# Start-up of the first two row blocks in the three-product graph layer (work split between the Scalar, Vector and Pool engines), and the split point of the last output span

A Trainium2 kernel in raw Bass, reviewed for correctness before it was run.

## The reference

~~~python
import numpy as np
import jax
import jax.numpy as jnp
def _softmax(x, axis=-1):
    return jax.nn.softmax(x, axis=axis)
def _gelu(x):
    return jax.nn.gelu(x, approximate=True)
def _silu(x):
    return jax.nn.silu(x)
def _sigmoid(x):
    return jax.nn.sigmoid(x)
def _layernorm(x, axis=-1, eps=1e-05):
    m = jnp.mean(x, axis=axis, keepdims=True)
    v = jnp.var(x, axis=axis, keepdims=True)
    return (x - m) / jnp.sqrt(v + eps)
def _scatter_add(tgt, idx, src, axis=0):
    return tgt.at[idx].add(src)
def _segment_sum(src, seg, n):
    return jax.ops.segment_sum(src, seg, n)
kernel_name = 'mk_adj_preln_d1_adj_r2_f6f162'
def setup_inputs(seed: int=0):
    np.random.seed(seed)
    _w = jnp.asarray
    def _rec_inputs():
        import jax
        import jax.numpy as jnp
        _gk = jax.random.key(seed)
        x = 7.22e-05 + 1 * jax.random.normal(jax.random.fold_in(_gk, 1), (1354, 512), jnp.float32)
        _a = jax.random.bernoulli(jax.random.fold_in(_gk, 2), 0.00295421, (1354, 1354))
        _a = jnp.logical_or(_a, jnp.swapaxes(_a, -1, -2))
        _a = jnp.logical_or(_a, jnp.eye(1354, dtype=bool))
        _af = _a.astype(jnp.float32)
        _d = jnp.maximum(_af.sum(-1), 1.0) ** (-0.5)
        _af = _af * _d[..., :, None] * _d[..., None, :]
        adj = _af
        return (x, adj)
    x, adj = _rec_inputs()
    def _L0_gnn_setup():
        import jax, jax.numpy as jnp
        import numpy as np
        N = 4096
        D = 512
        def adjacent_mat(adj):
            adj = adj + jnp.eye(adj.shape[0], dtype=adj.dtype)
            deg = jnp.sum(adj, axis=1)
            dinv = jnp.where(deg > 0, deg ** (-0.5), 0.0).astype(adj.dtype)
            return dinv[:, None] * adj * dinv[None, :]
        key = jax.random.key(seed)
        k1, k2 = jax.random.split(key)
        x = jax.random.normal(k1, (N, D), dtype=jnp.float32)
        Coefficient2 = 1e-08 * jnp.ones((N, N), dtype=jnp.float32)
        A = jax.random.uniform(k2, (N, N), dtype=jnp.float32)
        return {'x': x, 'Coefficient2': Coefficient2, 'A': A}
    _L0_gnn_all = _L0_gnn_setup()
    _L0_gnn_in = {k: v for k, v in _L0_gnn_all.items() if k in ()}
    del _L0_gnn_all
    return {'x': x, 'adj': adj}
def reference(x, adj):
    import jax
    import jax.numpy as jnp
    def _L0_gnn_ref(x, Coefficient2, A):
        import jax, jax.numpy as jnp
        import numpy as np
        N = 4096
        D = 512
        def adjacent_mat(adj):
            adj = adj + jnp.eye(adj.shape[0], dtype=adj.dtype)
            deg = jnp.sum(adj, axis=1)
            dinv = jnp.where(deg > 0, deg ** (-0.5), 0.0).astype(adj.dtype)
            return dinv[:, None] * adj * dinv[None, :]
        A_c = jax.lax.stop_gradient(A)
        adj = adjacent_mat((A_c + A_c.T) * 0.5)
        y = Coefficient2 @ adj
        y = y @ x
        return y
    h = jnp.maximum(_layernorm(x, axis=-1), 0.0)
    x = x + _L0_gnn_ref(h, adj, adj)
    return x
_drawn_inputs = setup_inputs
def setup_inputs(seed=0):
    import zlib
    import numpy as np
    out = dict(_drawn_inputs(seed))
    spreads = {}
    factors = {}
    for name, (base, spread) in spreads.items():
        noise = np.random.default_rng([zlib.crc32(name.encode()), seed]).standard_normal(out[name].shape)
        drawn = base * np.exp(spread * noise) if base else spread * noise
        out[name] = jnp.asarray(drawn.astype(out[name].dtype))
    for name, factor in factors.items():
        out[name] = (out[name] * factor).astype(out[name].dtype)
    return out
~~~

## The kernel before

This version passed the check below.

~~~python
import concourse.bass as bass
from concourse import mybir
from contextlib import ExitStack
P = 128
def graph_layer(nc: bass.Bass, x: bass.AP, A: bass.AP, AT_in: bass.AP, x_t: bass.AP, out_t: bass.AP):
    f32 = mybir.dt.float32
    f32r = mybir.dt.float32r
    ALU = mybir.AluOpType
    ACT = mybir.ActivationFunctionType
    D, N = out_t.shape
    NB = -(-N // P)
    FULL = NB - 1
    TAIL = N - FULL * P
    DUP = P - TAIL
    MIX = 3 * TAIL - P
    YROWS = A.shape[0] - NB * P
    X, Y = FULL, NB
    LO = 8
    LOC = LO * P
    HIC = N - LOC
    SECOND = [*range(LO, NB - 2), NB - 1, NB - 2]
    DB = D // P
    PIECE = 468
    PER_SLOT = 3
    SPANS = [(c0, min(PIECE, N - c0)) for c0 in range(0, N, PIECE)]
    K_SPLIT = 6
    AROWS = 6
    XBUFS = 3
    SLOTS = 3
    WARM = (14, 4, 3, 3)
    BY_KIND = 5
    HALF = D // 2
    EPS = 1e-5
    TINY = 1.1754943508222875e-38
    FIRST_CUTS = ((0, 832), (832, N))
    def rows_of(b):
        return YROWS if b == Y else P
    def cols_of(i):
        return TAIL if i == NB - 1 else P
    ctx = ExitStack()
    with ctx:
        def sb(name, shape, dt):
            return ctx.enter_context(nc.sbuf_tensor(name, shape, dt))
        def sem(name):
            return ctx.enter_context(nc.semaphore(name))
        def next_offset():
            return -(-nc.sbuf_base // 32) * 32
        def at(name, shape, dt, offset):
            return nc.alloc_sbuf_tensor_at(name, shape, dt, offset=offset)
        z_at = next_offset()
        sb("zone_z", [P, NB * 2 * D], f32)
        g_at = next_offset()
        sb("zone_g", [P, NB * 2 * D], f32)
        S = at("S", [P, AROWS, N], f32, z_at)
        x_at = z_at + -(-AROWS * N * 4 // 32) * 32
        x_in = at("x_in", [P, XBUFS, D], f32, x_at)
        xr = at("xr", [P, XBUFS, D], f32, x_at + XBUFS * D * 4)
        z = at("z", [P, NB, 2, D], f32r, z_at)
        g = at("g", [P, NB, 2, D], f32r, g_at)
        x_res = at("x_res", [P, DB, N], f32, g_at)
        y_out = at("y_out", [P, DB, N], f32, g_at + DB * N * 4)
        AT = sb("AT", [P, NB + 1, N], f32)
        S_hi = sb("S_hi", [P, NB + 1, HIC], f32)
        ring = sb("ring", [P, SLOTS, 2, NB * P], f32r)
        rest_tail = sb("rest_tail", [P, D], f32r)
        eye2 = sb("eye2", [P, P], f32)
        eye2_x = sb("eye2_x", [P, TAIL], f32)
        eye2_y = sb("eye2_y", [P, TAIL], f32)
        minus_rests = sb("minus_rests", [P, 1], f32)
        dup_rows = sb("dup_rows", [P, 1], f32)
        head_sign = sb("head_sign", [P, 1], f32)
        neg_half = sb("neg_half", [P, 2], f32)
        x_sum = sb("x_sum", [P, NB + 1], f32)
        minus_mean = sb("minus_mean", [P, NB + 1], f32)
        squares = sb("squares", [P, NB + 1], f32)
        positive = sb("positive", [P, NB + 1], f32)
        row_sum = sb("row_sum", [P, NB + 1, 2], f32)
        base = sb("base", [P, NB + 1, 2], f32)
        power = sb("power", [P, NB + 1, 2], f32)
        d_scale = sb("d_scale", [P, NB], f32)
        g_scale = sb("g_scale", [P, NB + 1], f32)
        bank = [ctx.enter_context(nc.psum_tensor(f"bank{b}", [P, D], f32)) for b in range(8)]
        load_first = [sem(f"load_first{j}") for j in range(len(FIRST_CUTS))]
        load_first_turned = [sem(f"load_first_turned{j}") for j in range(len(FIRST_CUTS))]
        load_row = [sem(f"load_row{b}") for b in range(1, NB + 1)]
        load_turned_row = [sem(f"load_turned_row{b}") for b in range(1, NB + 1)]
        load_x = [sem(f"load_x{b}") for b in range(NB + 1)]
        res_done = sem("res_done")
        tail_z_done = sem("tail_z_done")
        out_done = sem("out_done")
        warm_ready = sem("warm_ready")
        zeroed = sem("zeroed")
        eye_ready = sem("eye_ready")
        tail_eyes_ready = sem("tail_eyes_ready")
        masks_set = sem("masks_set")
        masks_ready = sem("masks_ready")
        first_diag_added = sem("first_diag_added")
        diag_added = sem("diag_added")
        row_summed = sem("row_summed")
        degree_ready = sem("degree_ready")
        x_summed = sem("x_summed")
        mean_ready = sem("mean_ready")
        squares_ready = sem("squares_ready")
        var_ready = sem("var_ready")
        power_ready = sem("power_ready")
        positive_ready = sem("positive_ready")
        d_ready = sem("d_ready")
        scale_ready = sem("scale_ready")
        xr_ready = sem("xr_ready")
        g_head = sem("g_head")
        first_g_right = sem("first_g_right")
        g_scaled = sem("g_scaled")
        g_ready = sem("g_ready")
        first_hi_copied = sem("first_hi_copied")
        heads = sem("heads")
        rests = sem("rests")
        chunk_used = sem("chunk_used")
        bank_done = sem("bank_done")
        z_head = sem("z_head")
        drained = sem("drained")
        piece_used = sem("piece_used")
        out_ready = sem("out_ready")
        C_SECOND = FULL + 1
        C_THIRD = C_SECOND + len(SECOND)
        PIECES = PER_SLOT * SLOTS
        NPIECES = len(SPANS) * NB
        def wait_slot(engine, c):
            before = c - SLOTS
            if before == FULL:
                engine.wait_ge(bank_done, LO)
            elif before >= 0:
                engine.wait_ge(chunk_used, before + 1 if before < FULL else before)
        def column(c):
            i = SECOND[c - C_SECOND]
            return (i - LO) * P, cols_of(i)
        def piece(q):
            span, k = divmod(q, NB)
            c0, w = SPANS[span]
            slot = (C_SECOND + q // PER_SLOT) % SLOTS
            at_col = q % PER_SLOT * 2 * PIECE
            both = ring.rearrange("p s t c -> p s (t c)")[:, slot, at_col:at_col + 2 * PIECE]
            return k, c0, w, both.rearrange("p (t c) -> p t c", t=2)
        def out_bank(span, j):
            return bank[4 * ((span + 1) % 2) + j][:, 0:SPANS[span][1]]
        def wait_piece_free(engine, q):
            if q < PIECES:
                engine.wait_ge(chunk_used, C_SECOND + q // PER_SLOT)
                return
            span, k = divmod(q - PIECES, NB)
            if k == FULL:
                engine.wait_ge(out_ready, (span + 1) * DB)
            else:
                engine.wait_ge(piece_used, span * FULL + k + 1)
        block = ctx.enter_context(nc.Block())
        @block.sync
        def _(sp):
            def fetch_x(b):
                r = rows_of(b)
                if b >= XBUFS:
                    sp.wait_ge(xr_ready, b - XBUFS + 1)
                sp.dma_start(x_in[0:r, b % XBUFS, :], x[b * P:b * P + r, :]).then_inc(load_x[b], 16)
            fetch_x(0)
            for j, (c0, c1) in enumerate(FIRST_CUTS):
                sp.dma_start(AT[:, 0, c0:c1], AT_in[0:P, c0:c1]).then_inc(load_first_turned[j], 16)
            for b in range(1, NB + 1):
                r = rows_of(b)
                fetch_x(b)
                if b >= AROWS:
                    sp.wait_ge(rests, b - AROWS + 1)
                    sp.wait_ge(first_hi_copied, 1)
                sp.dma_start(S[0:r, b % AROWS, :], A[b * P:b * P + r, :]).then_inc(load_row[b - 1], 16)
                sp.dma_start(AT[0:r, b, :], AT_in[b * P:b * P + r, :]).then_inc(load_turned_row[b - 1], 16)
            sp.wait_ge(drained, LO + SECOND.index(NB - 1) + 1)
            sp.dma_start(z[TAIL:P, X, 0, :].bitcast(f32), rest_tail[0:DUP, :].bitcast(f32)).then_inc(tail_z_done, 16)
            sp.dma_start(z[TAIL:MIX, X, 1, :].bitcast(f32),
                         rest_tail[DUP:TAIL, :].bitcast(f32)).then_inc(tail_z_done, 16)
            sp.wait_ge(chunk_used, C_THIRD - 1)
            sp.dma_start(x_res[:, :, :], x_t.rearrange("(j p) n -> p j n", p=P)).then_inc(res_done, 16)
            for c, (c0, w) in enumerate(SPANS):
                for j in range(DB):
                    sp.wait_ge(drained, NB + c * DB + j + 1)
                    sp.dma_start(out_t[j * P:(j + 1) * P, c0:c0 + w], y_out[:, j, c0:c0 + w]).then_inc(out_done, 16)
            sp.wait_ge(out_done, len(SPANS) * DB * 16)
        @block.gpsimd
        def _(pool):
            nc.gpsimd.memset(eye2[:], 0.0).then_inc(zeroed, 1)
            nc.gpsimd.memset(neg_half[:], -0.5)
            pool.wait_ge(zeroed, 1)
            nc.gpsimd.affine_select(out=eye2[:], in_=eye2[:], compare_op=ALU.not_equal, fill=2.0, base=0,
                                    pattern=[[-1, P]], channel_multiplier=1).then_inc(eye_ready, 1)
            def add_diagonal(b):
                r = rows_of(b)
                pool.wait_ge(load_row[b - 1], 16)
                if b < FULL:
                    blocks, eye = S[:, b % AROWS, b * P:(b + 1) * P], eye2[:, :]
                else:
                    pool.wait_ge(tail_eyes_ready, 4)
                    blocks, eye = S[0:r, b % AROWS, FULL * P:N], (eye2_x if b == X else eye2_y)[0:r, :]
                nc.gpsimd.tensor_tensor(blocks, blocks, eye, ALU.add).then_inc(diag_added, 1)
            def powers(b):
                r = rows_of(b)
                pool.wait_ge(squares_ready, b + 1)
                nc.gpsimd.tensor_scalar(base[0:r, b, 0:1], squares[0:r, b:b + 1], 1.0 / D, EPS,
                                        ALU.mult, ALU.add).then_inc(var_ready, 1)
                pool.wait_ge(var_ready, b + 1)
                pool.wait_ge(degree_ready, b + 1)
                nc.gpsimd.tensor_tensor(power[0:r, b, :], base[0:r, b, :], neg_half[0:r, :],
                                        ALU.pow).then_inc(power_ready, 1)
            def tail_masks():
                nc.gpsimd.memset(eye2_x[:], 0.0).then_inc(masks_set, 1)
                nc.gpsimd.memset(eye2_y[:], 0.0).then_inc(masks_set, 1)
                nc.gpsimd.memset(minus_rests[:], -1.0).then_inc(masks_set, 1)
                nc.gpsimd.memset(dup_rows[:], 1.0).then_inc(masks_set, 1)
                nc.gpsimd.memset(head_sign[:], -1.0).then_inc(masks_set, 1)
                pool.wait_ge(masks_set, 5)
                nc.gpsimd.affine_select(out=eye2_x[:], in_=eye2_x[:], compare_op=ALU.not_equal, fill=2.0, base=0,
                                        pattern=[[-1, TAIL]], channel_multiplier=1).then_inc(tail_eyes_ready, 1)
                nc.gpsimd.affine_select(out=eye2_y[:], in_=eye2_y[:], compare_op=ALU.not_equal, fill=2.0, base=0,
                                        pattern=[[-1, TAIL]], channel_multiplier=1).then_inc(tail_eyes_ready, 1)
                nc.gpsimd.affine_select(out=minus_rests[:], in_=minus_rests[:], compare_op=ALU.is_gt, fill=0.0,
                                        base=TAIL, pattern=[[0, 1]], channel_multiplier=-1).then_inc(masks_ready, 1)
                nc.gpsimd.affine_select(out=dup_rows[:], in_=dup_rows[:], compare_op=ALU.is_ge, fill=0.0,
                                        base=-TAIL, pattern=[[0, 1]], channel_multiplier=1).then_inc(masks_ready, 1)
                nc.gpsimd.affine_select(out=head_sign[:], in_=head_sign[:], compare_op=ALU.is_ge, fill=1.0,
                                        base=-TAIL, pattern=[[0, 1]], channel_multiplier=1).then_inc(masks_ready, 1)
                pool.wait_ge(tail_eyes_ready, 2)
                nc.gpsimd.affine_select(out=eye2_x[:], in_=eye2_x[:], compare_op=ALU.not_equal, fill=2.0, base=-TAIL,
                                        pattern=[[-1, TAIL]], channel_multiplier=1).then_inc(tail_eyes_ready, 1)
                nc.gpsimd.affine_select(out=eye2_y[:, DUP:TAIL], in_=eye2_y[:, DUP:TAIL], compare_op=ALU.not_equal,
                                        fill=2.0, base=-TAIL, pattern=[[-1, TAIL - DUP]],
                                        channel_multiplier=1).then_inc(tail_eyes_ready, 1)
            tail_masks()
            pool.wait_ge(eye_ready, 1)
            for b in range(NB + 1):
                powers(b)
                if b < NB:
                    add_diagonal(b + 1)
        @block.scalar
        def _(act):
            def x_moments(b):
                r = rows_of(b)
                if b >= XBUFS:
                    act.wait_ge(g_ready, b - XBUFS + 1)
                act.wait_ge(load_x[b], 16)
                nc.scalar.activation(xr[0:r, b % XBUFS, :], x_in[0:r, b % XBUFS, :], ACT.Copy,
                                     accum_out=x_sum[0:r, b:b + 1]).then_inc(x_summed, 1)
                act.wait_ge(x_summed, b + 1)
                nc.scalar.mul(minus_mean[0:r, b:b + 1], x_sum[0:r, b:b + 1], -1.0 / D).then_inc(mean_ready, 1)
            def x_centre(b):
                r = rows_of(b)
                act.wait_ge(mean_ready, b + 1)
                nc.scalar.activation(xr[0:r, b % XBUFS, :], x_in[0:r, b % XBUFS, :], ACT.Square,
                                     bias=minus_mean[0:r, b:b + 1],
                                     accum_out=squares[0:r, b:b + 1]).then_inc(squares_ready, 1)
                act.wait_ge(squares_ready, b + 1)
                nc.scalar.activation(xr[0:r, b % XBUFS, :], x_in[0:r, b % XBUFS, :], ACT.Relu,
                                     bias=minus_mean[0:r, b:b + 1]).then_inc(xr_ready, 1)
            def head_row(k):
                wait_slot(act, k)
                act.wait_ge(row_summed, 2 * k + 1 if k > 0 else 2)
                nc.scalar.copy(ring[:, k % SLOTS, 0, 0:LOC], S[:, k % AROWS, 0:LOC]).then_inc(heads, 1)
            def copy_first_hi():
                act.wait_ge(row_summed, 2)
                nc.scalar.copy(S_hi[:, 0, :], S[:, 0, LOC:N]).then_inc(first_hi_copied, 1)
            def scale_g(b):
                r = rows_of(b)
                act.wait_ge(scale_ready, b + 1)
                act.wait_ge(xr_ready, b + 1)
                w = HALF if b == 0 else D
                nc.scalar.activation(g[0:r, min(b, FULL), b - min(b, FULL), 0:w], xr[0:r, b % XBUFS, 0:w], ACT.Copy,
                                     scale=g_scale[0:r, b:b + 1]).then_inc(g_head, 1)
            def head_column(c):
                c0, cols = column(c)
                wait_slot(act, c)
                v = ring[:, c % SLOTS, 0, :].rearrange("p (k c) -> p k c", c=P)
                nc.scalar.copy(v[:, :, 0:cols], S_hi[:, 0:NB, c0:c0 + cols]).then_inc(heads, 1)
            def head_piece(q):
                k, c0, w, both = piece(q)
                wait_piece_free(act, q)
                nc.scalar.copy(both[:, 0, 0:w], AT[:, k, c0:c0 + w]).then_inc(heads, 1)
            def z_evac(i, src):
                r = cols_of(i)
                for part in (0,) if i < FULL else (0, 1):
                    nc.scalar.activation(z[0:r, i, part, :], src[0:r, :], ACT.Copy,
                                         scale=d_scale[0:r, i:i + 1]).then_inc(z_head, 1)
            for j, (c0, c1) in enumerate(FIRST_CUTS):
                act.dma_start(S[:, 0, c0:c1], A[0:P, c0:c1]).then_inc(load_first[j], 16)
            x_moments(0)
            x_centre(0)
            head_row(0)
            scale_g(0)
            x_moments(1)
            x_centre(1)
            copy_first_hi()
            head_row(1)
            scale_g(1)
            x_moments(2)
            x_centre(2)
            for n in range(2, FULL):
                head_row(n)
                x_moments(n + 1)
                scale_g(n)
                x_centre(n + 1)
            head_row(X)
            x_moments(Y)
            x_centre(Y)
            scale_g(X)
            scale_g(Y)
            act.wait_ge(row_summed, 2 * NB + 2)
            head_column(C_SECOND)
            head_column(C_SECOND + 1)
            act.wait_ge(rests, FULL + 1)
            act.wait_ge(g_ready, NB + 1)
            act.wait_ge(d_ready, NB)
            for i in range(LO):
                act.wait_ge(bank_done, i + 1)
                z_evac(i, bank[i])
            head_column(C_SECOND + 2)
            for s, i in enumerate(SECOND):
                act.wait_ge(chunk_used, C_SECOND + s)
                z_evac(i, bank[s])
                for q in range(s * PER_SLOT, (s + 1) * PER_SLOT):
                    head_piece(q)
            for q in range(PIECES, NPIECES):
                head_piece(q)
        @block.vector
        def _(dve):
            def add_first_rows():
                dve.wait_ge(load_first[0], 16)
                dve.wait_ge(eye_ready, 1)
                nc.vector.tensor_tensor(S[:, 0, 0:P], S[:, 0, 0:P], eye2[:, :], ALU.add).then_inc(first_diag_added, 1)
                dve.wait_ge(first_diag_added, 1)
                for j, (c0, c1) in enumerate(FIRST_CUTS):
                    dve.wait_ge(load_first[j], 16)
                    dve.wait_ge(load_first_turned[j], 16)
                    nc.vector.scalar_tensor_tensor(out=S[:, 0, c0:c1], in0=S[:, 0, c0:c1], scalar=1.0,
                                                   in1=AT[:, 0, c0:c1], op0=ALU.mult, op1=ALU.add,
                                                   accum_out=row_sum[:, 0, j:j + 1]).then_inc(row_summed, 1)
            def add_rows(b):
                r = rows_of(b)
                dve.wait_ge(load_turned_row[b - 1], 16)
                dve.wait_ge(diag_added, b)
                nc.vector.scalar_tensor_tensor(out=S[0:r, b % AROWS, 0:LOC], in0=S[0:r, b % AROWS, 0:LOC], scalar=1.0,
                                               in1=AT[0:r, b, 0:LOC], op0=ALU.mult, op1=ALU.add,
                                               accum_out=row_sum[0:r, b, 0:1]).then_inc(row_summed, 1)
                nc.vector.scalar_tensor_tensor(out=S_hi[0:r, b, :], in0=S[0:r, b % AROWS, LOC:N], scalar=1.0,
                                               in1=AT[0:r, b, LOC:N], op0=ALU.mult, op1=ALU.add,
                                               accum_out=row_sum[0:r, b, 1:2]).then_inc(row_summed, 1)
            def degree(b):
                r = rows_of(b)
                dve.wait_ge(row_summed, 2 * b + 2)
                nc.vector.tensor_scalar(base[0:r, b, 1:2], row_sum[0:r, b, 0:1], row_sum[0:r, b, 1:2], TINY,
                                        ALU.add, ALU.max).then_inc(degree_ready, 1)
                nc.vector.tensor_scalar(positive[0:r, b:b + 1], row_sum[0:r, b, 0:1], row_sum[0:r, b, 1:2], 0.0,
                                        ALU.add, ALU.is_gt).then_inc(positive_ready, 1)
            def scales(b):
                r = rows_of(b)
                dve.wait_ge(power_ready, b + 1)
                dve.wait_ge(positive_ready, b + 1)
                nc.vector.tensor_scalar(g_scale[0:r, b:b + 1], power[0:r, b, 1:2], positive[0:r, b:b + 1],
                                        power[0:r, b, 0:1], ALU.mult, ALU.mult).then_inc(scale_ready, 1)
            def right_of_first_g():
                dve.wait_ge(xr_ready, 1)
                dve.wait_ge(scale_ready, 1)
                nc.vector.tensor_scalar(g[:, 0, 0, HALF:D], xr[:, 0, HALF:D], g_scale[:, 0:1], None,
                                        ALU.mult).then_inc(first_g_right, 1)
            def z_scale(b):
                nc.vector.tensor_tensor(d_scale[:, b:b + 1], power[:, b, 1:2], positive[:, b:b + 1],
                                        ALU.mult).then_inc(d_ready, 1)
            def rest_row(k):
                dve.wait_ge(heads, k + 1)
                nc.vector.tensor_tensor(ring[:, k % SLOTS, 1, 0:LOC], S[:, k % AROWS, 0:LOC],
                                        ring[:, k % SLOTS, 0, 0:LOC].bitcast(f32), ALU.subtract).then_inc(rests, 1)
            def mixed_tail(dst, head, source):
                return nc.vector.scalar_tensor_tensor(out=dst, in0=head, scalar=minus_rests[0:MIX, :], in1=source,
                                                      op0=ALU.mult, op1=ALU.add)
            def rest_tail_row():
                dve.wait_ge(heads, X + 1)
                dve.wait_ge(masks_ready, 3)
                mixed_tail(ring[0:MIX, X % SLOTS, 1, 0:LOC], ring[0:MIX, X % SLOTS, 0, 0:LOC].bitcast(f32),
                           S[0:MIX, Y % AROWS, 0:LOC]).then_inc(rests, 1)
            def rest_g(b):
                dve.wait_ge(g_head, b + 1)
                if b == 0:
                    dve.wait_ge(first_g_right, 1)
                nc.vector.scalar_tensor_tensor(out=g[:, b, 1, :], in0=xr[:, b % XBUFS, :],
                                               scalar=g_scale[:, b:b + 1], in1=g[:, b, 0, :].bitcast(f32),
                                               op0=ALU.mult, op1=ALU.subtract).then_inc(g_ready, 1)
            def tail_g(b):
                r = rows_of(b)
                part = b - X
                dve.wait_ge(g_head, b + 1)
                dve.wait_ge(scale_ready, b + 1)
                nc.vector.tensor_scalar(xr[0:r, b % XBUFS, :], xr[0:r, b % XBUFS, :], g_scale[0:r, b:b + 1],
                                        dup_rows[0:r, :], ALU.mult, ALU.mult).then_inc(g_scaled, 1)
                dve.wait_ge(g_scaled, part + 1)
                nc.vector.scalar_tensor_tensor(out=g[0:r, FULL, part, :], in0=g[0:r, FULL, part, :].bitcast(f32),
                                               scalar=head_sign[0:r, :], in1=xr[0:r, b % XBUFS, :],
                                               op0=ALU.mult, op1=ALU.add).then_inc(g_ready, 1)
            def rest_column(c):
                c0, cols = column(c)
                dve.wait_ge(heads, c + 1)
                v = ring[:, c % SLOTS, :, :].rearrange("p t (k c) -> p t k c", c=P)
                nc.vector.tensor_tensor(v[:, 1, 0:FULL, 0:cols], S_hi[:, 0:FULL, c0:c0 + cols],
                                        v[:, 0, 0:FULL, 0:cols].bitcast(f32), ALU.subtract)
                mixed_tail(v[0:MIX, 1, FULL, 0:cols], v[0:MIX, 0, FULL, 0:cols].bitcast(f32),
                           S_hi[0:MIX, Y, c0:c0 + cols]).then_inc(rests, 1)
            def rest_piece(q):
                k, c0, w, both = piece(q)
                dve.wait_ge(heads, C_THIRD + q + 1)
                if k < FULL:
                    nc.vector.tensor_tensor(both[:, 1, 0:w], AT[:, k, c0:c0 + w], both[:, 0, 0:w].bitcast(f32),
                                            ALU.subtract).then_inc(rests, 1)
                else:
                    mixed_tail(both[0:MIX, 1, 0:w], both[0:MIX, 0, 0:w].bitcast(f32),
                               AT[0:MIX, Y, c0:c0 + w]).then_inc(rests, 1)
            def z_rest(i, src, so_far):
                r = cols_of(i)
                dst = z[0:r, i, 1, :] if i < FULL else rest_tail[0:r, :]
                dve.wait_ge(z_head, so_far)
                nc.vector.scalar_tensor_tensor(out=dst, in0=src[0:r, :], scalar=d_scale[0:r, i:i + 1],
                                               in1=z[0:r, i, 0, :].bitcast(f32), op0=ALU.mult,
                                               op1=ALU.subtract).then_inc(drained, 1)
            def results(span):
                c0, w = SPANS[span]
                for j in range(DB):
                    dve.wait_ge(out_ready, span * DB + j + 1)
                    nc.vector.tensor_tensor(y_out[:, j, c0:c0 + w], out_bank(span, j), x_res[:, j, c0:c0 + w],
                                            ALU.add).then_inc(drained, 1)
            nc.vector.memset(g[:, FULL, 0, :].bitcast(f32), 1.0).then_inc(warm_ready, 1)
            add_first_rows()
            degree(0)
            scales(0)
            right_of_first_g()
            rest_row(0)
            rest_g(0)
            for n in range(1, FULL):
                add_rows(n)
                degree(n)
                z_scale(n - 1)
                if n > 1:
                    rest_g(n - 1)
                scales(n)
                rest_row(n)
            add_rows(X)
            degree(X)
            z_scale(FULL - 1)
            rest_g(FULL - 1)
            scales(X)
            add_rows(Y)
            degree(Y)
            z_scale(X)
            rest_tail_row()
            tail_g(X)
            scales(Y)
            tail_g(Y)
            dve.wait_ge(first_hi_copied, 1)
            rest_column(C_SECOND)
            rest_column(C_SECOND + 1)
            dve.wait_ge(d_ready, NB)
            for i in range(LO):
                z_rest(i, bank[i], i + 1)
            rest_column(C_SECOND + 2)
            so_far = LO
            for s, i in enumerate(SECOND):
                so_far += 1 if i < FULL else 2
                z_rest(i, bank[s], so_far)
                for q in range(s * PER_SLOT, (s + 1) * PER_SLOT):
                    rest_piece(q)
            dve.wait_ge(res_done, 16)
            for q in range(PIECES, NPIECES):
                span, k = divmod(q - PIECES, NB)
                if k == FULL:
                    results(span)
                rest_piece(q)
            results(len(SPANS) - 1)
        @block.tensor
        def _(pe):
            def product(dst, c, at_col, m, rhs, r, parts, first, final):
                stationary = ring[0:r, c % SLOTS, parts[0], at_col:at_col + m]
                return nc.tensor.matmul(dst, stationary, rhs[0:r, parts[1], :], start=first, stop=final)
            def step(k):
                pe.wait_ge(heads, k + 1)
                pe.wait_ge(g_head, k + 1)
                if k < BY_KIND:
                    order = [(i, parts) for parts in ((0, 0), (1, 0), (0, 1)) for i in range(LO)]
                else:
                    order = [(i, parts) for i in range(LO) for parts in ((0, 0), (0, 1), (1, 0))]
                    pe.wait_ge(rests, k + 1)
                    pe.wait_ge(g_ready, k + 1)
                for i, parts in order:
                    if k < BY_KIND and i == 0 and parts == (1, 0):
                        pe.wait_ge(rests, k + 1)
                    if k < BY_KIND and i == 0 and parts == (0, 1):
                        pe.wait_ge(g_ready, k + 1)
                    last = product(bank[i][:, :], k, i * P, P, g[:, k], P, parts, k == 0 and parts == (0, 0), False)
                last.then_inc(chunk_used, 1)
            def tail_step():
                pe.wait_ge(rests, X + 1)
                pe.wait_ge(g_ready, NB + 1)
                for i in range(LO):
                    product(bank[i][:, :], X, i * P, P, g[:, FULL], P, (0, 0), False, False)
                    product(bank[i][:, :], X, i * P, P, g[:, FULL], MIX, (1, 1), False, True).then_inc(bank_done, 1)
            def second(c, dst, m):
                pe.wait_ge(rests, c + 1)
                for k in range(NB):
                    ways = ((0, 0), (0, 1), (1, 0)) if k < FULL else ((0, 0), (1, 1))
                    for parts in ways:
                        last = product(dst, c, k * P, m, g[:, k], MIX if parts == (1, 1) else P, parts,
                                       k == 0 and parts == (0, 0), k == FULL and parts == ways[-1])
                last.then_inc(chunk_used, 1)
            def third(span, k, j):
                _, _, w, both = piece(span * NB + k)
                ways = ((0, 0), (0, 1), (1, 0)) if k < FULL else ((0, 0), (1, 1))
                for parts in ways:
                    r = MIX if parts == (1, 1) else P
                    last = nc.tensor.matmul(out_bank(span, j), z[0:r, k, parts[0], j * P:(j + 1) * P],
                                            both[0:r, parts[1], 0:w], start=k == 0 and parts == (0, 0),
                                            stop=k == FULL and parts == ways[-1])
                return last
            for ready, count in zip((warm_ready, row_summed, degree_ready, power_ready), WARM):
                pe.wait_ge(ready, 1)
                for _ in range(count):
                    nc.tensor.matmul(bank[LO - 1][:, :], g[:, FULL, 0, 0:P], g[:, FULL, 0, :], start=True, stop=True)
            pe.wait_ge(first_g_right, 1)
            for k in range(FULL):
                step(k)
            tail_step()
            for s, i in enumerate(SECOND):
                pe.wait_ge(drained, s + 1)
                second(C_SECOND + s, bank[s][0:cols_of(i), :], cols_of(i))
            pe.wait_ge(drained, LO)
            final = len(SPANS) - 1
            for span in range(len(SPANS)):
                for k in range(NB if span < final else K_SPLIT):
                    pe.wait_ge(rests, C_THIRD + span * NB + k + 1)
                    if span == 0 and k == LO:
                        pe.wait_ge(drained, LO + 1)
                    if span == 0 and k == FULL - 1:
                        pe.wait_ge(drained, NB)
                    if span == 0 and k == FULL:
                        pe.wait_ge(tail_z_done, 32)
                    if span > 1 and k == 0:
                        pe.wait_ge(drained, NB + (span - 1) * DB)
                    for j in range(DB):
                        last = third(span, k, j)
                        if k == FULL:
                            last.then_inc(out_ready, 1)
                    if k < FULL:
                        last.then_inc(piece_used, 1)
            pe.wait_ge(rests, C_THIRD + NPIECES)
            for j in range(DB):
                for k in range(K_SPLIT, NB):
                    last = third(final, k, j)
                last.then_inc(out_ready, 1)
def kernel(x, adj):
    import numpy as np
    import concourse.bacc as bacc
    from concourse.bass_utils import run_bass_kernel_spmd
    nc = bacc.Bacc("TRN2", target_bir_lowering=False, num_devices=1)
    x = np.ascontiguousarray(x)
    adj = np.ascontiguousarray(adj)
    n = x.shape[0]
    full = n // P * P
    tail = n - full
    order = np.concatenate([np.arange(n), full + np.arange(P - tail), full + np.arange(tail),
                            full + np.arange(P - tail, tail)])
    def blocks(a):
        return np.ascontiguousarray(np.pad(a[order], ((0, -len(order) % 32), (0, 0))))
    arrays, args = {}, []
    for name, a in (("x", blocks(x)), ("adj", blocks(adj)), ("adj_t", blocks(adj.T)),
                    ("x_t", np.ascontiguousarray(x.T))):
        arrays[f"in_{name}_dram"] = a
        args.append(nc.dram_tensor(f"in_{name}_dram", a.shape, mybir.dt.from_np(a.dtype), kind="ExternalInput").ap())
    args.append(nc.dram_tensor("out_dram", x.T.shape, mybir.dt.float32, kind="ExternalOutput").ap())
    graph_layer(nc, *args)
    r = run_bass_kernel_spmd(nc, [arrays], core_ids=[0])
    return np.ascontiguousarray(r.results[0]["out_dram"].T)
~~~

## The change

The change shortens the path to the first real matmul. The first row's head copy is cut in two so it can follow the two row-sum pieces, and part of its rest is computed early. Pool computes the reciprocal deviation of block 0 without waiting for the degree, and Vector forms the whole of the first scaled `g` head from two factors. The Scalar/Vector sharing of a `g` head moves from block 0 to block 1, and `K_SPLIT` goes from 6 to 9 so that fewer products remain in the column-by-column finish.

~~~diff
--- before.py
+++ after.py
@@ -22,9 +22,10 @@
     DB = D // P
     PIECE = 468
     PER_SLOT = 3
     SPANS = [(c0, min(PIECE, N - c0)) for c0 in range(0, N, PIECE)]
-    K_SPLIT = 6
+    K_SPLIT = 9
+    REST_EARLY = 3 * P
     AROWS = 6
     XBUFS = 3
     SLOTS = 3
     WARM = (14, 4, 3, 3)
@@ -78,8 +79,9 @@
         base = sb("base", [P, NB + 1, 2], f32)
         power = sb("power", [P, NB + 1, 2], f32)
         d_scale = sb("d_scale", [P, NB], f32)
         g_scale = sb("g_scale", [P, NB + 1], f32)
+        first_factor = sb("first_factor", [P, 1], f32)
         bank = [ctx.enter_context(nc.psum_tensor(f"bank{b}", [P, D], f32)) for b in range(8)]
         load_first = [sem(f"load_first{j}") for j in range(len(FIRST_CUTS))]
         load_first_turned = [sem(f"load_first_turned{j}") for j in range(len(FIRST_CUTS))]
         load_row = [sem(f"load_row{b}") for b in range(1, NB + 1)]
@@ -107,9 +109,13 @@
         d_ready = sem("d_ready")
         scale_ready = sem("scale_ready")
         xr_ready = sem("xr_ready")
         g_head = sem("g_head")
-        first_g_right = sem("first_g_right")
+        first_rstd_ready = sem("first_rstd_ready")
+        first_factor_ready = sem("first_factor_ready")
+        first_head = sem("first_head")
+        first_rest = sem("first_rest")
+        second_g_right = sem("second_g_right")
         g_scaled = sem("g_scaled")
         g_ready = sem("g_ready")
         first_hi_copied = sem("first_hi_copied")
         heads = sem("heads")
@@ -196,8 +202,18 @@
                 else:
                     pool.wait_ge(tail_eyes_ready, 4)
                     blocks, eye = S[0:r, b % AROWS, FULL * P:N], (eye2_x if b == X else eye2_y)[0:r, :]
                 nc.gpsimd.tensor_tensor(blocks, blocks, eye, ALU.add).then_inc(diag_added, 1)
+            def first_powers():
+                pool.wait_ge(squares_ready, 1)
+                nc.gpsimd.tensor_scalar(base[:, 0, 0:1], squares[:, 0:1], 1.0 / D, EPS,
+                                        ALU.mult, ALU.add).then_inc(var_ready, 1)
+                pool.wait_ge(var_ready, 1)
+                nc.gpsimd.tensor_tensor(power[:, 0, 0:1], base[:, 0, 0:1], neg_half[:, 0:1],
+                                        ALU.pow).then_inc(first_rstd_ready, 1)
+                pool.wait_ge(degree_ready, 1)
+                nc.gpsimd.tensor_tensor(power[:, 0, 1:2], base[:, 0, 1:2], neg_half[:, 0:1],
+                                        ALU.pow).then_inc(power_ready, 1)
             def powers(b):
                 r = rows_of(b)
                 pool.wait_ge(squares_ready, b + 1)
                 nc.gpsimd.tensor_scalar(base[0:r, b, 0:1], squares[0:r, b:b + 1], 1.0 / D, EPS,
@@ -230,9 +246,11 @@
                                         fill=2.0, base=-TAIL, pattern=[[-1, TAIL - DUP]],
                                         channel_multiplier=1).then_inc(tail_eyes_ready, 1)
             tail_masks()
             pool.wait_ge(eye_ready, 1)
-            for b in range(NB + 1):
+            first_powers()
+            add_diagonal(1)
+            for b in range(1, NB + 1):
                 powers(b)
                 if b < NB:
                     add_diagonal(b + 1)
         @block.scalar
@@ -254,20 +272,25 @@
                                      accum_out=squares[0:r, b:b + 1]).then_inc(squares_ready, 1)
                 act.wait_ge(squares_ready, b + 1)
                 nc.scalar.activation(xr[0:r, b % XBUFS, :], x_in[0:r, b % XBUFS, :], ACT.Relu,
                                      bias=minus_mean[0:r, b:b + 1]).then_inc(xr_ready, 1)
+            def head_first_row():
+                act.wait_ge(row_summed, 1)
+                nc.scalar.copy(ring[:, 0, 0, 0:FIRST_CUTS[0][1]], S[:, 0, 0:FIRST_CUTS[0][1]]).then_inc(first_head, 1)
+                act.wait_ge(row_summed, 2)
+                nc.scalar.copy(ring[:, 0, 0, FIRST_CUTS[0][1]:LOC], S[:, 0, FIRST_CUTS[0][1]:LOC]).then_inc(heads, 1)
             def head_row(k):
                 wait_slot(act, k)
-                act.wait_ge(row_summed, 2 * k + 1 if k > 0 else 2)
+                act.wait_ge(row_summed, 2 * k + 1)
                 nc.scalar.copy(ring[:, k % SLOTS, 0, 0:LOC], S[:, k % AROWS, 0:LOC]).then_inc(heads, 1)
             def copy_first_hi():
                 act.wait_ge(row_summed, 2)
                 nc.scalar.copy(S_hi[:, 0, :], S[:, 0, LOC:N]).then_inc(first_hi_copied, 1)
             def scale_g(b):
                 r = rows_of(b)
                 act.wait_ge(scale_ready, b + 1)
                 act.wait_ge(xr_ready, b + 1)
-                w = HALF if b == 0 else D
+                w = HALF if b == 1 else D
                 nc.scalar.activation(g[0:r, min(b, FULL), b - min(b, FULL), 0:w], xr[0:r, b % XBUFS, 0:w], ACT.Copy,
                                      scale=g_scale[0:r, b:b + 1]).then_inc(g_head, 1)
             def head_column(c):
                 c0, cols = column(c)
@@ -286,10 +309,9 @@
             for j, (c0, c1) in enumerate(FIRST_CUTS):
                 act.dma_start(S[:, 0, c0:c1], A[0:P, c0:c1]).then_inc(load_first[j], 16)
             x_moments(0)
             x_centre(0)
-            head_row(0)
-            scale_g(0)
+            head_first_row()
             x_moments(1)
             x_centre(1)
             copy_first_hi()
             head_row(1)
@@ -358,13 +380,27 @@
                 dve.wait_ge(power_ready, b + 1)
                 dve.wait_ge(positive_ready, b + 1)
                 nc.vector.tensor_scalar(g_scale[0:r, b:b + 1], power[0:r, b, 1:2], positive[0:r, b:b + 1],
                                         power[0:r, b, 0:1], ALU.mult, ALU.mult).then_inc(scale_ready, 1)
-            def right_of_first_g():
+            def first_g_factor():
+                dve.wait_ge(first_rstd_ready, 1)
+                dve.wait_ge(positive_ready, 1)
+                nc.vector.tensor_tensor(first_factor[:, :], power[:, 0, 0:1], positive[:, 0:1],
+                                        ALU.mult).then_inc(first_factor_ready, 1)
+            def head_of_first_g():
                 dve.wait_ge(xr_ready, 1)
-                dve.wait_ge(scale_ready, 1)
-                nc.vector.tensor_scalar(g[:, 0, 0, HALF:D], xr[:, 0, HALF:D], g_scale[:, 0:1], None,
-                                        ALU.mult).then_inc(first_g_right, 1)
+                dve.wait_ge(first_factor_ready, 1)
+                dve.wait_ge(power_ready, 1)
+                nc.vector.tensor_scalar(g[:, 0, 0, :], xr[:, 0, :], power[:, 0, 1:2], first_factor[:, :],
+                                        ALU.mult, ALU.mult).then_inc(g_head, 1)
+            def right_of_second_g():
+                dve.wait_ge(xr_ready, 2)
+                dve.wait_ge(scale_ready, 2)
+                nc.vector.tensor_scalar(g[:, 1, 0, HALF:D], xr[:, 1, HALF:D], g_scale[:, 1:2], None,
+                                        ALU.mult).then_inc(second_g_right, 1)
+            def rest_first_row(c0, c1, signal):
+                nc.vector.tensor_tensor(ring[:, 0, 1, c0:c1], S[:, 0, c0:c1], ring[:, 0, 0, c0:c1].bitcast(f32),
+                                        ALU.subtract).then_inc(signal, 1)
             def z_scale(b):
                 nc.vector.tensor_tensor(d_scale[:, b:b + 1], power[:, b, 1:2], positive[:, b:b + 1],
                                         ALU.mult).then_inc(d_ready, 1)
             def rest_row(k):
@@ -381,9 +417,11 @@
                            S[0:MIX, Y % AROWS, 0:LOC]).then_inc(rests, 1)
             def rest_g(b):
                 dve.wait_ge(g_head, b + 1)
                 if b == 0:
-                    dve.wait_ge(first_g_right, 1)
+                    dve.wait_ge(scale_ready, 1)
+                if b == 1:
+                    dve.wait_ge(second_g_right, 1)
                 nc.vector.scalar_tensor_tensor(out=g[:, b, 1, :], in0=xr[:, b % XBUFS, :],
                                                scalar=g_scale[:, b:b + 1], in1=g[:, b, 0, :].bitcast(f32),
                                                op0=ALU.mult, op1=ALU.subtract).then_inc(g_ready, 1)
             def tail_g(b):
@@ -429,19 +467,25 @@
                                             ALU.add).then_inc(drained, 1)
             nc.vector.memset(g[:, FULL, 0, :].bitcast(f32), 1.0).then_inc(warm_ready, 1)
             add_first_rows()
             degree(0)
+            first_g_factor()
+            dve.wait_ge(first_head, 1)
+            rest_first_row(0, REST_EARLY, first_rest)
+            head_of_first_g()
             scales(0)
-            right_of_first_g()
-            rest_row(0)
+            dve.wait_ge(heads, 1)
+            rest_first_row(REST_EARLY, LOC, rests)
             rest_g(0)
             for n in range(1, FULL):
                 add_rows(n)
                 degree(n)
                 z_scale(n - 1)
                 if n > 1:
                     rest_g(n - 1)
                 scales(n)
+                if n == 1:
+                    right_of_second_g()
                 rest_row(n)
             add_rows(X)
             degree(X)
             z_scale(FULL - 1)
@@ -481,15 +525,19 @@
                 return nc.tensor.matmul(dst, stationary, rhs[0:r, parts[1], :], start=first, stop=final)
             def step(k):
                 pe.wait_ge(heads, k + 1)
                 pe.wait_ge(g_head, k + 1)
+                if k == 1:
+                    pe.wait_ge(second_g_right, 1)
                 if k < BY_KIND:
                     order = [(i, parts) for parts in ((0, 0), (1, 0), (0, 1)) for i in range(LO)]
                 else:
                     order = [(i, parts) for i in range(LO) for parts in ((0, 0), (0, 1), (1, 0))]
                     pe.wait_ge(rests, k + 1)
                     pe.wait_ge(g_ready, k + 1)
                 for i, parts in order:
+                    if k == 0 and i == 0 and parts == (1, 0):
+                        pe.wait_ge(first_rest, 1)
                     if k < BY_KIND and i == 0 and parts == (1, 0):
                         pe.wait_ge(rests, k + 1)
                     if k < BY_KIND and i == 0 and parts == (0, 1):
                         pe.wait_ge(g_ready, k + 1)
@@ -521,9 +569,8 @@
             for ready, count in zip((warm_ready, row_summed, degree_ready, power_ready), WARM):
                 pe.wait_ge(ready, 1)
                 for _ in range(count):
                     nc.tensor.matmul(bank[LO - 1][:, :], g[:, FULL, 0, 0:P], g[:, FULL, 0, :], start=True, stop=True)
-            pe.wait_ge(first_g_right, 1)
             for k in range(FULL):
                 step(k)
             tail_step()
             for s, i in enumerate(SECOND):
~~~

## The check

The check is the build for the chip, then a run in the instruction-level simulator with its race detector on. The run must end, and the outputs must be finite and agree with the reference within bounds. The ways it can end:

A. it passes
B. a data race: two accesses to the same memory (SBUF, PSUM or DRAM) that nothing orders, a PSUM bank conflict among them
C. a semaphore race: a wait that different increments can meet, or an increment or clear that is not ordered with a wait and can change what the wait sees
D. deadlock or hang: instructions wait on each other for ever, whether the build finds the cycle, the simulator stops, or the run times out
E. NaN or inf turns up in an output or on the way
F. wrong values: finite, but they differ from the reference by more than the check allows
G. a read of memory that was never written or still holds another tile's data, or an access out of bounds
H. the build refuses the kernel: no space, an operand or instruction that the hardware rules do not allow, or a check of the builder such as low-precision accumulation
I. the chip stops the program with an error

## The review, before the run

Sizes: N = 1354, NB = 11, FULL = 10, TAIL = 74, LOC = 1024, three spans, 33 pieces, nine piece places.

**`g_head`, the place that deserves the least trust.** It now has two producers. `head_of_first_g` on Vector gives the first increment, and `scale_g(1)` onward on Scalar gives the rest.
- A wait for 1 would be unsafe if Scalar could increment first. `scale_g(1)` waits `scale_ready` ≥ 2, which comes from `scales(1)`.
- Vector issues `scales(1)` only after `rest_g(0)` has passed `dve.wait_ge(g_head, b + 1)` with b = 0. The chain is first increment, Vector wait, `scales(1)`, `scale_ready` 2, Scalar.
- The increments are therefore totally ordered. The total is 1 + 9 + 2 = 12, as before, so every `b + 1` and `k + 1` threshold keeps its meaning.

**First row of `ring` and `S`.**
- Scalar copies 0:832 after `row_summed` ≥ 1. Vector's second sum is then writing `S` 832:1354, which is disjoint.
- The early rest reads head columns 0:384 after `first_head`. The late rest, 384:1024, waits `heads` ≥ 1, which follows the second copy.
- PE waits `heads` before the (0, 0) products. Before the (1, 0) products it waits both `first_rest` and `rests` at i = 0. The second wait makes the first redundant, which costs time but is safe.
- `heads` and `rests` still rise once for row 0. SP refills `S` slot 0 after `rests` ≥ 1 and `first_hi_copied`, so both rests, both head copies and the high copy are behind it.

**`xr` reuse.** `x_moments(3)` overwrites slot 0 after `g_ready` ≥ 1, from `rest_g(0)`, which Vector issues after `head_of_first_g`. Slot 1 needs `g_ready` ≥ 2, after `right_of_second_g` and `rest_g(1)`; the latter also waits `second_g_right`.

**Block 1's head.** Scalar writes columns 0:256 and Vector writes 256:512. `step(1)` waits `g_head` ≥ 2 and `second_g_right`, so both halves are covered. Removing the `first_g_right` wait is sound because `g_head` ≥ 1 now covers all of block 0.

**Pool.** `first_powers` gives one `var_ready` and one `power_ready`, so the later `b + 1` waits still match. The two `power` columns are separate words. Vector waits `first_rstd_ready` for column 0 and `power_ready` for column 1 before using each. `first_factor` is written whole and awaited through `first_factor_ready`. `neg_half` has no semaphore of its own, but its memset is issued before the `affine_select` that raises `eye_ready`, and Pool waits `eye_ready` ≥ 1 before `first_powers`; the earlier passing version had the same wait before its first `powers`.

**Deadlock at the start.** Vector's new waits need Scalar's `x_centre(0)` and `head_first_row`, and Pool's `first_powers`. These need only loads, `row_summed` ≤ 2 and `degree_ready` 1, all issued earlier on Vector. `right_of_second_g` needs `xr_ready` 2, which Scalar reaches before `head_row(1)`. No cycle appears.

**`K_SPLIT` = 9.**
- In the final span PE now consumes k = 0..8 in the first loop, so it needs piece 30. `head_piece(30)` waits `out_ready` ≥ 8, which PE gave at the end of span 1. Vector runs `results(1)` just before `rest_piece(30)`, and that needs the same eight increments.
- Piece 31 needs `piece_used` ≥ 21 and piece 32 needs 22. PE supplies 29 in total.
- Only pieces 31 and 32 remain for the last loop, which waits `rests` for all 33.
- Span 2 reuses banks 4–7 after `drained` ≥ 15, so `results(0)` has finished. `results(1)` reads banks 0–3. Each final bank raises `out_ready` only after its own last product. `start` is still set once per bank, at k = 0.

**Numerics.** The head is `xr * power * (rstd * positive)`, while `g_scale` multiplies in another order. `rest_g(0)` subtracts the stored head from `xr * g_scale`, so the last-bit difference moves into the rest.

**Build.** Allocations come to roughly 208,770 bytes per partition. The Trainium skill's "SBUF — State Buffer" page gives about 208 KiB usable (212,992 bytes), so the extra [P, 1] tile fits. Four more semaphores on balance stay below the 256 on the core, of which some are reserved. The two-scalar `tensor_scalar` form with [P, 1] fp32 operands was already used. All new operands start at partition 0, and no name of a removed semaphore remains.

Chances: A 92%, B 2%, C 2%, D 1%, E 0.5%, F 1%, G 0.5%, H 0.8%, I 0.2%.

Forecast: A.

## The result

The version passed the check. It also gave the right result on a Trainium2 chip.

## Why

The version passed the simulator check and gave the right result on the chip. No run with a part left out is shown, so the slips below are worked out from the code and were not run.

**One counter, two producers.** `g_head` first rises in `head_of_first_g` on Vector and then in `scale_g(1)` onward on Scalar.
- Vector issues `rest_g(0)`, which waits `dve.wait_ge(g_head, b + 1)` with b = 0, and only later issues `scales(1)`.
- Scalar's `scale_g(1)` waits `act.wait_ge(scale_ready, b + 1)`, which is 2, so it cannot increment `g_head` first.
- The total is 1 + 9 + 2 = 12, and `tail_g(Y)` waits for 12.
- Had `scale_g(0)` stayed in Scalar's stream, block 0 would have counted twice. `step(1)` could then have passed its wait before Scalar wrote block 1's left half.

**Block 1's head in two halves.** `w = HALF if b == 1 else D` keeps Scalar off the columns that `right_of_second_g` writes. `g_head` ≥ 2 covers only the left half, so PE also has `pe.wait_ge(second_g_right, 1)` and `rest_g(1)` has the matching wait. Without PE's wait, the (0, 0) products of `step(1)` could read the right half unordered. With `b == 0` left in place, both engines would write that half.

**The first row in pieces.**
- Scalar's copy of columns 0:832 may run beside Vector's second sum, which writes 832:1354. The bytes are disjoint.
- The early rest covers 0:384 and follows `dve.wait_ge(first_head, 1)`. An early piece wider than 832 would have read head columns not yet covered by that wait.
- PE does not wait on `first_head`. It is covered through `g_head` ≥ 1, because Vector passes `first_head` before it issues `head_of_first_g`.
- The refill of `S` slot 0 on SP waits `rests` ≥ 1, which the late rest raises. The early rest's read is behind it only because Vector's queue runs in order.

**The factor for the first head.** `first_factor` is written by Vector and read by the same engine as a per-partition scalar. The code puts `dve.wait_ge(first_factor_ready, 1)` between the two. The Trainium skill's "VectorE: DVE Perf Modes" page reports such an operand read stale when no semaphore stands between two consecutive instructions. Here one other Vector instruction, the early rest, lies between. The page measured that one intervening Vector operation removes the stale read, but that is a measurement and not a guarantee, so the wait should stay.

**The last span.** With `K_SPLIT = 9` PE consumes pieces 22 to 30 in the first loop.
- Piece 30 takes the place of piece 21, the last of span 1. It waits `out_ready` ≥ 8, and PE reaches 8 before span 2 starts.
- Pieces 31 and 32 wait `piece_used` ≥ 21 and ≥ 22, which the first two steps of span 2 supply.
- `rests` totals 11 + 3 + 33 = 47, which is `C_THIRD + NPIECES`. Row 0 still adds only one, since the early rest signals `first_rest` instead. Signalling `rests` twice would have shifted every later threshold.
- Span 2 writes banks 4 to 7 after `drained` ≥ 15. `results(1)` reads banks 0 to 3.

**Numerics.** The first head uses another order of multiplication than `g_scale`, but `rest_g(0)` subtracts the stored head, so the difference goes into the rest.

The evidence does not settle which of the new waits are individually needed. It also does not show whether the version is faster: PE still waits `rests` right after `first_rest` at the same product.

## On a chip

The skill's Vector page reports a same-engine read of a scalar that the instruction just before wrote as stale on trn2 when no semaphore stands between the two; here `dve.wait_ge(first_factor_ready, 1)` stands between the write of `first_factor` and its read. Here the chip run also gave the right result, but nothing shown says how many runs were made or how fast they were.

## The review in hindsight

The forecast was right. The deciding step was the chain "first increment, Vector wait, `scales(1)`, `scale_ready` 2, Scalar", which turned the most suspicious place, a counter with two producers, into a total order. The recount of pieces 30, 31 and 32 closed the `K_SPLIT` change with numbers.

Two steps were thinner than they looked. "PE waits `heads` before the (0, 0) products" does not say what covers the first copy: `heads` is raised by the second, which Scalar's queue runs after the first, and an explicit chain also runs through `first_head`, Vector and `g_head`. "both rests, both head copies and the high copy are behind it" relies, for the early rest, on Vector's queue order, which the review did not state. Neither changes the forecast.

## What to carry to other kernels

When work moves from one engine to another, list every increment of each counter it touches and prove that the producers are ordered with each other wherever a wait takes less than the total, and that the total is unchanged or every threshold is changed with it. When a write is split in two, check that every consumer waits for each part that it reads, directly or through a chain that can be quoted. When a loop split point moves, recompute which buffer reuse waits the consumer must now feed before it can go on.
